# A change to a kernel

A Trainium2 kernel in raw Bass. Each change is traced through the code before it is run; then its result is given, and at the end why.

## The kernel

This version passes the check below. Parts that the changes do not touch are left out, as marked.

~~~python
import itertools
from contextlib import ExitStack
import numpy as np
import concourse.bass as bass
from concourse import mybir
ALU = mybir.AluOpType
ACT = mybir.ActivationFunctionType
F32 = mybir.dt.float32
BF16 = mybir.dt.bfloat16
I32 = mybir.dt.int32
X_AXIS = mybir.AxisListType.X
PSUM_BANK = 512
P = 128
D = 256
DC = D // P
CTX = 12544
TILE = 7
# ... lines 18 to 34 left out
    def sb(self, name, shape, dt=F32):
        return self.mem.enter_context(self.nc.sbuf_tensor(f"{self.name}_{name}", shape, dt))
# ... lines 37 to 83 left out
    def link(ins):
        count[0] += 1
        ins.then_inc(sem, 1)
        eng.wait_ge(sem, count[0])
# ... lines 88 to 93 left out
def spread(ap, n):
    return ap.unsqueeze(2).to_broadcast([ap.shape[0], ap.shape[1], n])
def repeat(ap, n):
    return ap.unsqueeze(1).to_broadcast([ap.shape[0], n, ap.shape[1]])
def product(pe, out, pairs):
    for i, (lhs, rhs) in enumerate(pairs):
        last = pe.matmul(out, lhs, rhs, start=i == 0, stop=i == len(pairs) - 1)
    return last
def transposes(pe, out, src, ident, n):
    for c in range(n):
        last = pe.transpose(out[:, c, :], src[:, c * P:(c + 1) * P], ident)
    return last
def idle_products(pe, K, bank, n):
    for _ in range(n):
        pe.matmul(bank[:, 0:2 * P], K.ident, K.idle, start=True, stop=True)
def norm_buffers(st, tag):
    return st.sb(f"{tag}_stats", [P, 6]), st.sb(f"{tag}_mv", [P, 4])
def norm_vector(dve, link, st, tag, x, out, bufs, eps=LN_EPS):
# ... lines 112 to 124 left out
def softmax_vector(dve, link, st, tag, src, e, small, scale, mask=None, meanwhile=None):
    heads, n = e.shape[1], e.shape[2]
    if mask is not None:
        link(dve.scalar_tensor_tensor(out=e, in0=src, scalar=scale, in1=repeat(mask, heads),
                                      op0=ALU.mult, op1=ALU.add))
# ... lines 130 to 141 left out
    act.activation(e, e, ACT.Exp, scale=scale).then_inc(st(f"{tag}_exp"), 1)
# ... lines 143 to 151 left out
HELD = SLOT_LAG + 1
# ... lines 153 to 155 left out
class Quantise:
    def __init__(self, st, K, name, tag, first, pieces):
        self.st, self.K, self.name, self.tag, self.pieces = st, K, name, tag, pieces
# ... lines 159 to 163 left out
    def some(self, dve, count):
# ... lines 165 to 186 left out
def stage_slots(nc, K, T):
    with Stage(nc, "slots") as st:
        W = {**K.weights.parts("slots"), **K.weights.parts("gates")}
# ... lines 190 to 197 left out
        qT = st.sb("qT", [P, DC, P])
        qkT = st.sb("qkT", [P, DC, P])
# ... lines 200 to 205 left out
        small = st.sb("small", [P, 8])
        top = st.sb("top", [P, HELD, TILE])
        bias = st.sb("bias", [P, HELD, TILE])
        total = st.sb("total", [P, HELD, TILE])
        weight = st.sb("weight", [P, HELD, TILE])
        square = chunks(K.weights.beyond("patt", TILE * D), D)
# ... lines 212 to 216 left out
        mm = st.psum("mm", 2)
# ... lines 218 to 221 left out
        qT_mm, qkT_mm = two(mm[:, 512:512 + D]), two(mm[:, 512 + D:1024])
# ... lines 223 to 230 left out
        with nc.Block() as block:
# ... lines 232 to 322 left out
            def _(act):
                norm_scalar(act, st, "ln", lnb)
                def exponentials(n):
                    g, b, a = n % GROUPS, n % 2, n % HELD
                    act.wait_ge(st("bias"), n + 1)
                    for t in range(TILE):
                        last = act.activation(probs[:, a, t], sc[b][:, t], ACT.Exp, bias=bias[:, a, t:t + 1],
                                              scale=K.rinv[:, g * TILE + t:g * TILE + t + 1], accum_out=total[:, a, t:t + 1])
                    last.then_inc(st("exp"), 1)
                def squares(g):
# ... lines 333 to 361 left out
            def _(dve):
# ... lines 363 to 386 left out
                def squares(g):
# ... lines 388 to 408 left out
                    dve.tensor_copy(qT[:, :], qT_mm).then_inc(st("qT"), 1)
# ... lines 410 to 462 left out
def maxima_vector(dve, st, tag, src, top, groups):
    per = top.shape[1] // groups
    for g in range(groups):
        some = slice(g * per, (g + 1) * per)
        dve.wait_ge(st(f"{tag}_scores"), g + 1)
        dve.tensor_reduce(top[:, some], src[:, some], X_AXIS, ALU.max, negate=True).then_inc(st(f"{tag}_top"), 1)
def copies_vector(dve, st, tag, out, src, groups):
    per = out.shape[1] // groups
    for g in range(groups):
        some = slice(g * per, (g + 1) * per)
# ... lines 473 to 477 left out
        last = pe.transpose(out[:, h], e[:, h], K.ident)
# ... lines 479 to 482 left out
        for hd in range(4 * g, 4 * g + 4):
# ... lines 484 to 509 left out
def stage_pattention(nc, K, T):
    with Stage(nc, "patt") as st:
        W0 = K.weights.parts("patt")
        W = {n: chunks(ap, 4 * D if n == "fk" else D) for n, ap in W0.items() if n != "head_mask"}
# ... lines 514 to 520 left out
        qT = st.sb("qT", [P, DC, P])
# ... lines 522 to 528 left out
        small = st.sb("small", [P, 2, 16])
# ... lines 530 to 533 left out
        mm = st.psum("mm", 4)
# ... lines 535 to 553 left out
        with nc.Block() as block:
# ... lines 555 to 558 left out
            def _(act):
# ... lines 560 to 569 left out
                def copy_up(n):
                    c, o, bank = lots[n]
# ... lines 572 to 579 left out
                for j in range(2):
                    act.activation(ef[:, j * 512:(j + 1) * 512], f_sc[:, j * 512:(j + 1) * 512], ACT.Exp, bias=top["f"][:, 2:3],
                                   accum_out=root[:, j:j + 1]).then_inc(st("f_exp"), 1)
# ... lines 583 to 586 left out
            def _(pe):
# ... lines 588 to 599 left out
                def turn_up(n):
                    c, o, bank = lots[n]
# ... lines 602 to 697 left out
                dve.tensor_scalar(qT[:, :], qT_mm, HEAD16 ** -0.5, None, ALU.mult).then_inc(st("qT"), 1)
# ... lines 699 to 740 left out
        W = K.weights.parts("quant")
# ... lines 742 to 750 left out
        small = st.sb("small", [P, 4])
# ... lines 752 to 837 left out
class CtxAttention:
    def __init__(self, st, K, T, scale, qT, early, pad=None, load_rows=False):
        self.load_rows, self.early = load_rows, early
        self.st, self.K, self.T, self.scale, self.qT, self.pad = st, K, T, scale, qT, pad
# ... lines 842 to 848 left out
        self.turned = st.psum("turned", 2)
# ... lines 850 to 852 left out
        st = self.st
# ... lines 854 to 867 left out
        st, K = self.st, self.K
# ... lines 869 to 908 left out
    def scalar(self, act):
        st = self.st
        def exponentials(g):
# ... lines 912 to 916 left out
            act.activation(self.e[:, g % 2], src, ACT.Exp, bias=run[:, 1:2], scale=self.scale if self.pad is None else 1.0,
                           accum_out=run[:, 4:5]).then_inc(st("exp"), 1)
            act.activation(run[:, 3:4], run[:, 2:3], ACT.Exp).then_inc(st("decay"), 1)
        def copy(g):
            act.wait_ge(st("turned_mm"), g + 1)
            if g >= 2:
                act.wait_ge(st("attended"), g - 1)
            act.copy(self.eT[:, g % 2, 4:TILE], self.eT_mm[:, 4:TILE]).then_inc(st("turned_act"), 1)
# ... lines 925 to 930 left out
    def vector(self, dve):
        st, acc = self.st, self.acc
        link = linked(dve, st("flash_step"))
# ... lines 934 to 955 left out
        def copy(g):
            dve.wait_ge(st("turned_mm"), g + 1)
            if g >= 2:
                dve.wait_ge(st("attended"), g - 1)
            dve.tensor_copy(self.eT[:, g % 2, 0:4], self.eT_mm[:, 0:4]).then_inc(st("turned_dve"), 1)
# ... lines 961 to 987 left out
        W = K.weights.parts("padded")
# ... lines 989 to 996 left out
        mm = st.psum("mm", 1)
# ... lines 998 to 1053 left out
        mm = st.psum("mm", 1)
# ... lines 1055 to 1084 left out
def stage_folded_attention(nc, K, T):
    with Stage(nc, "folded") as st:
        W = K.weights.parts("fold")
# ... lines 1088 to 1094 left out
        qT = st.sb("qT", [P, DC, P])
# ... lines 1096 to 1099 left out
        small = st.sb("small", [P, 3, 16])
        lnb = norm_buffers(st, "ln")
        sc = st.psum("scores", 4)
        mm = st.psum("mm", 4)
# ... lines 1104 to 1110 left out
        with nc.Block() as block:
# ... lines 1112 to 1122 left out
            def _(act):
# ... lines 1124 to 1132 left out
                def copy(g):
                    act.wait_ge(st("sdpa_probsT_mm"), g + 1)
                    act.copy(prT[:, 4 * g:4 * g + 4], headsT[:, 4 * g:4 * g + 4]).then_inc(st("sdpa_probsT"), 1)
# ... lines 1136 to 1189 left out
            def _(dve):
# ... lines 1191 to 1201 left out
                dve.tensor_scalar(qT[:, :], T_mm[:, 0], HEAD16 ** -0.5, None, ALU.mult).then_inc(st("qT"), 1)
                for c in range(DC):
                    dve.tensor_tensor(kblk[:, c], repeat(T_mm[:, 1, c], 8), spread(W["head_mask"], P), ALU.mult).then_inc(st("kblk"), 1)
                maxima_vector(dve, st, "sdpa", heads, small[:, 0, :], 4)
                link(dve.tensor_tensor(K.x, K.x, W["bo"], ALU.add))
                for g in range(4):
                    some = slice(4 * g, 4 * g + 4)
                    dve.wait_ge(st("sdpa_exp"), g + 1)
                    link(dve.reciprocal(small[:, 2, some], small[:, 1, some]))
                    dve.tensor_tensor(pr[:, some], pr[:, some], spread(small[:, 2, some], P), ALU.mult).then_inc(st("sdpa_probs"), 1)
# ... lines 1212 to 1223 left out
QUARTERS, QUARTER = 4, 32
SLOT = SLOT_W1 + SLOT_W2
class ExpertRing:
# ... lines 1227 to 1229 left out
        self.w2 = [place[:, SLOT_W1:SLOT_W1 + SLOT_W2].rearrange("p (a c n) -> p a c n", a=2, n=D) for place in places]
# ... lines 1231 to 1237 left out
    def fetch_w2(self, eng, p, halves=range(2)):
        for a in halves:
            eng.dma_start(self.w2[p % SLOTS][:, a], self.T["moe_w2"][2 * p + a].rearrange("(c p) f -> p c f", p=P)).then_inc(self.w2_in[self.turn(p)[0]], 16)
# ... lines 1241 to 1244 left out
def stage_experts(nc, K, T):
    with Stage(nc, "moe") as st:
        W = K.weights.parts("moe")
        wg = chunks(W["wg"], EXPERTS)
        w1, w2 = K.ring.w1, K.ring.w2
# ... lines 1250 to 1255 left out
        small = st.sb("small", [P, 8])
# ... lines 1257 to 1264 left out
        mm = st.psum("mm", 1)
# ... lines 1266 to 1270 left out
        turned = st.psum("turned", 1)
        y_mm = st.psum("y", 1)[:, 0:D]
        with nc.Block() as block:
# ... lines 1274 to 1288 left out
            def _(act):
                norm_scalar(act, st, "ln", lnb)
                act.wait_ge(st("shifted"), 1)
                act.activation(g[:, :], g[:, :], ACT.Exp, accum_out=small[:, 1:2]).then_inc(st("exp"), 1)
                act.wait_ge(st("sent_mm"), 1)
                act.copy(back[:, :], wide[:, :].rearrange("p (e k) -> p e k", k=P)).then_inc(st("back"), 1)
                for p in range(COUPLES):
# ... lines 1296 to 1298 left out
                    act.copy(hiddenT[:, p % 2].rearrange("p k a s -> p (k a s)"), turned[:, :]).then_inc(st("hiddenT"), 1)
                root_table(act, K)
            @block.tensor
            def _(pe):
# ... lines 1303 to 1307 left out
                product(pe, gate_mm, [(hT[:, c], wg[:, c]) for c in range(DC)]).then_inc(st("gate_mm"), 1)
# ... lines 1309 to 1366 left out
            def _(dve):
# ... lines 1368 to 1374 left out
                dve.tensor_scalar(g[:, :], gate_mm, small[:, 0:1], None, ALU.subtract).then_inc(st("shifted"), 1)
# ... lines 1376 to 1423 left out
class Ring:
    def __init__(self, st):
        self.st, self.place, self.count = st, {}, {"act": 0, "dve": 0}
# ... lines 1427 to 1452 left out
    def bank(self, item):
# ... lines 1454 to 1465 left out
def stage_cross_heads(nc, K, T):
    with Stage(nc, "cross") as st:
        W = K.weights.parts("cross")
# ... lines 1469 to 1496 left out
        def bank(item):
# ... lines 1498 to 1513 left out
        with nc.Block() as block:
# ... lines 1515 to 1536 left out
            def _(pe):
# ... lines 1538 to 1633 left out
                product(pe, sc[:, 2 * PSUM_BANK:2 * PSUM_BANK + D], [(oT[:, c], wo[:, c]) for c in range(DC)]).then_inc(st("y_mm"), 1)
            @block.scalar
            def _(act):
                norm_scalar(act, st, "ln", lnb)
                def store(item):
                    if ring.user(item) == "act":
                        src, dst = (stored_keys if item[0] == "keys" else stored_values)(item)
                        ring.await_filled(act, item)
                        act.copy(dst, src).then_inc(st("emptied_act"), 1)
                def copy(u, t):
                    item = ("turn", u, t)
                    if ring.user(item) == "act":
                        ring.await_filled(act, item)
                        if u >= 2:
                            act.wait_ge(st("attended"), u - 1)
                        act.copy(eT[:, u % 2, t], bank(item)).then_inc(st("emptied_act"), 1)
                def exponentials(u):
                    act.wait_ge(st("shift"), u + 1)
                    for j in range(SETS):
                        rows = s_buf[:, u % 2, j]
                        act.activation(rows, rows, ACT.Exp, bias=shift[:, u % 2, j:j + 1], scale=SCALE).then_inc(st("exp"), 1)
                for p in range(KEY_PIECES):
                    store(("keys", 0, p))
                for u in range(STEPS + 2):
# ... lines 1658 to 1664 left out
                    if u < STEPS:
                        exponentials(u)
                        if u % SETS == SETS - 1:
# ... lines 1668 to 1671 left out
                            act.activation(decay[:, :], spread(fell[:, :], COLS), ACT.Exp, scale=SCALE).then_inc(st("decay"), 1)
# ... lines 1673 to 1678 left out
            def _(dve):
# ... lines 1680 to 1699 left out
                def copy(u, t):
                    item = ("turn", u, t)
                    if ring.user(item) == "dve":
                        ring.await_filled(dve, item)
                        if u >= 2:
                            dve.wait_ge(st("attended"), u - 1)
                        dve.tensor_copy(eT[:, u % 2, t], bank(item)).then_inc(st("emptied_dve"), 1)
# ... lines 1707 to 1724 left out
                def shifts(u):
# ... lines 1726 to 1731 left out
                    if s == SETS - 1:
                        if g:
                            dve.wait_ge(st("decay"), g)
                        dve.tensor_tensor(fell[:, :], top[:, g % 2], top[:, 1 - g % 2], ALU.subtract).then_inc(st("fell"), 1)
                def add(g):
                    item = ("decay", g)
                    ring.await_filled(dve, item)
                    dve.tensor_tensor(acc[:, :], acc[:, :], bank(item), ALU.mult).then_inc(st("emptied_dve"), 1)
# ... lines 1740 to 1766 left out
HEADS4, HEAD64 = 4, 64
CONV, SHORT, LONG = 4, 5, 64
# ... lines 1769 to 1775 left out
VECTOR_LONG = 14
# ... lines 1777 to 1783 left out
def stage_delta(nc, K, T):
    with Stage(nc, "delta") as st:
        W = K.weights.parts("delta")
        wqkv = [chunks(W[n], D) for n in ("wq", "wk", "wv")]
        wb, w1, w2, wo = chunks(W["wb"], HEADS4), chunks(W["w1"], D), chunks(W["w2"], 4), chunks(W["wo"], D)
# ... lines 1789 to 1793 left out
        raw = st.sb("raw", [P, 3, DC, CONV - 1 + P])
# ... lines 1795 to 1798 left out
        qk = st.sb("qk", [P, 2, D])
# ... lines 1800 to 1805 left out
        norms = st.sb("norms", [P, 3, 8])
# ... lines 1807 to 1824 left out
        small = st.sb("small", [P, 2, HEADS4])
# ... lines 1826 to 1837 left out
        with nc.Block() as block:
# ... lines 1839 to 1842 left out
            def _(pe):
# ... lines 1844 to 1851 left out
                last.then_inc(st("qkv_mm"), 1)
                product(pe, b[0][:, D:D + HEADS4], [(hT[:, k], wb[:, k]) for k in range(DC)]).then_inc(st("beta_mm"), 1)
                fir_places = iter(enumerate(taps_in_turn))
                for n, (_, ac, k) in itertools.islice(fir_places, 3 * DC * CONV):
                    a, c = ac // DC, ac % DC
                    pe.wait_ge(st("raw"), a + 1)
# ... lines 1858 to 1884 left out
                qT, kT, kbT = T3[:, 0], T3[:, 1], T3[:, 2]
# ... lines 1886 to 1944 left out
                product(pe, b[3][:, D:2 * D], [(oT[:, c], wo[:, c]) for c in range(DC)]).then_inc(st("y_mm"), 1)
            @block.scalar
            def _(act):
# ... lines 1948 to 1951 left out
                def diagonal_some(count):
                    for n, (kind, c, k) in itertools.islice(diagonal_places, count):
                        if n >= DIAGONALS:
                            act.wait_ge(st("filtered"), n - DIAGONALS + 1)
                        act.activation(diagonals[:, n % DIAGONALS], K.ident, ACT.Copy, scale=taps_of[kind][:, c, k:k + 1]).then_inc(st("diagonal"), 1)
# ... lines 1957 to 1964 left out
                act.wait_ge(st("sumsq"), 1)
                act.activation(norms[:, 1, :], norms[:, 0, :], ACT.Sqrt).then_inc(st("lengths"), 1)
# ... lines 1967 to 1969 left out
                act.activation(temp[:, 2:3], temp[:, 1:2], ACT.Ln, bias=1.0).then_inc(st("log"), 1)
                act.wait_ge(st("msq"), 1)
                act.activation(stats[:, :, :, 3].rearrange("p h a -> p a h"), msq[:, :], ACT.Sqrt, scale=float(HEAD64)).then_inc(st("l2"), 1)
                for c in range(DC):
                    act.wait_ge(st("gate_mm"), c + 1)
                    act.activation(gateT[:, c].rearrange("p (h k) -> p h k", k=P), gate_in[c], ACT.Gelu, bias=W["b1"][:, c:c + 1]).then_inc(st("gateT"), 1)
                softmax_scalar(act, st, "mix", probs[:, :], 1.0)
                act.wait_ge(st("o_msq"), 1)
                act.activation(norms[:, 1, 0:4], norms[:, 0, 0:4], ACT.Sqrt).then_inc(st("o_rms"), 1)
                root_table(act, K)
            @block.gpsimd
            def _(pool):
                pool.memset(raw[:, :, :, 0:CONV - 1], 0.0).then_inc(st("raw_zero"), 1)
                pool.memset(vT[:, :, 0:PAD], 0.0).then_inc(st("v_zero"), 1)
            @block.vector
            def _(dve):
# ... lines 1986 to 1989 left out
                dve.wait_ge(st("qkv_mm"), 1)
# ... lines 1991 to 1993 left out
                for a in range(3):
                    dve.tensor_copy(raw[:, a, :, CONV - 1:], two(b[1 + a][:, 0:D])).then_inc(st("raw"), 1)
# ... lines 1996 to 2002 left out
                dve.memset(marks[:, 1:2], 0.0).then_inc(st("sumsq"), 1)
# ... lines 2004 to 2007 left out
                dve.wait_ge(st("lengths"), 1)
# ... lines 2009 to 2012 left out
                dve.tensor_tensor(heads_of(kb[:, :]), heads_of(qk[:, 1]), spread(beta[:, :], HEAD64), ALU.mult).then_inc(st("unit"), 1)
# ... lines 2014 to 2019 left out
                def tap_some(count):
                    for kind, c, k in itertools.islice(tap_places, count):
                        length, total = (SHORT, short_sum[:, c]) if kind == "short" else (VECTOR_LONG, long_sum[:, :])
# ... lines 2023 to 2036 left out
                def squares(part, rows):
# ... lines 2038 to 2051 left out
                dve.tensor_tensor(E[:, 1], A[:, 1], repeat(joinT[:, 1], HEADS4), ALU.mult).then_inc(st("E"), 1)
                link(dve.tensor_tensor(inv[:, 0], A[:, 0], repeat(join[:, 0], HEADS4), ALU.mult))
                link(dve.tensor_tensor(inv[:, 1], A[:, 1], repeat(joinT[:, 0], HEADS4), ALU.mult))
                dve.tensor_tensor(inv[:, 0], ident4, inv[:, 0], ALU.subtract).then_inc(st("inv"), 1)
                dve.tensor_tensor(inv[:, 1], ident4, inv[:, 1], ALU.subtract).then_inc(st("inv_rows"), 1)
                def edges(n):
                    dve.tensor_tensor(E[:, n % 2], A[:, 1], repeat(joinT[:, n], HEADS4), ALU.mult).then_inc(st("E"), 1)
                for n in range(1, LEVELS):
# ... lines 2060 to 2083 left out
                    dve.tensor_tensor(inv[:, 0], inv[:, 0], two(b[5][:, :]), ALU.subtract).then_inc(st("inv"), 1)
                    dve.wait_ge(st("IEI_rows_mm"), n)
                    dve.tensor_tensor(inv[:, 1], inv[:, 1], two(b[6][:, :]), ALU.subtract).then_inc(st("inv_rows"), 1)
# ... lines 2087 to 2109 left out
                link(dve.tensor_scalar(bias2[:, :], W["b2"], temp[:, 5:6], None, ALU.mult))
# ... lines 2111 to 2116 left out
                flat = probs[:, :].rearrange("p h k -> p (h k)")
                link(dve.scalar_tensor_tensor(out=flat, in0=b[6][:, 0:16], scalar=temp[:, 5:6], in1=bias2[:, :], op0=ALU.mult, op1=ALU.add))
                link(dve.tensor_reduce(small[:, 0], probs[:, :], X_AXIS, ALU.max))
                dve.tensor_tensor(probs[:, :], probs[:, :], spread(small[:, 0], 4), ALU.subtract).then_inc(st("mix_shifted"), 1)
                dve.wait_ge(st("mix_exp"), 1)
                link(dve.tensor_reduce(small[:, 1], probs[:, :], X_AXIS, ALU.add))
                link(dve.reciprocal(small[:, 1], small[:, 1]))
                link(dve.scalar_tensor_tensor(out=probs[:, :], in0=probs[:, :], scalar=1.0 - 2 * FLOOR, in1=spread(small[:, 1], 4),
                                              op0=ALU.mult, op1=ALU.mult))
                link(dve.tensor_tensor(weights[:, :], probs[:, :].rearrange("p h a -> p a h"), floors[:, :].rearrange("p h a -> p a h"), ALU.add))
                link(dve.tensor_tensor(rows_of(slice(0, 4), zz), rows_of(slice(0, 4)), spread(flat3(weights[:, :]), HEAD64), ALU.mult))
# ... lines 2128 to 2130 left out
                link(dve.tensor_reduce(norms[:, 0, 0:4], heads_of(oo[:, :]), X_AXIS, ALU.add))
                dve.tensor_scalar(norms[:, 0, 0:4], norms[:, 0, 0:4], 1.0 / HEAD64, 1e-5, ALU.mult, ALU.add).then_inc(st("o_msq"), 1)
                link(dve.tensor_tensor(o[:, :], o[:, :], W["rms_w"], ALU.mult))
                dve.wait_ge(st("o_rms"), 1)
                link(dve.reciprocal(norms[:, 2, 0:4], norms[:, 1, 0:4]))
                dve.tensor_tensor(heads_of(o[:, :]), heads_of(o[:, :]), spread(norms[:, 2, 0:4], HEAD64), ALU.mult).then_inc(st("o"), 1)
                dve.wait_ge(st("oT_mm"), 1)
                dve.tensor_copy(oT[:, :], two(b[3][:, 0:D])).then_inc(st("oT"), 1)
                residual_vector(dve, st, K.x, b[3][:, D:2 * D], "y_mm")
LAYERS, HEADS8 = 2, 8
INNER = HEADS8 * HEAD64
IC = INNER // P
HID = int(D * 4 * 2 / 3)
# ... lines 2144 to 2150 stand in the diff
    def __init__(self, nc, T, rotary, layers):
        self.T, self.rotary, self.layers = T, rotary, layers
        self.arrived = [semaphore(nc, f"arrived_local{n}") for n in range(LAYERS)]
    def fetch(self, eng, n):
        if n == 0:
            eng.dma_start(self.rotary, self.T["w_rotary"]).then_inc(self.arrived[0], 16)
# ... lines 2157 to 2159 left out
def stage_local(nc, K, T):
    with Stage(nc, "local") as st:
        R = parts_of(K.local.rotary, ROTARY_SPEC)
        layers = [parts_of(K.local.layers[:, n], LOCAL_SPEC) for n in range(LAYERS)]
        layers = [(W, chunks(W["wqkv"], 3 * INNER), chunks(W["wo"], D), chunks(W["w1"], 2 * HPAD), chunks(W["w2"], D)) for W in layers]
        x = st.sb("x", [P, D])
        hT = st.sb("hT", [P, DC, P])
        v = st.sb("v", [P, INNER])
# ... lines 2168 to 2173 stand in the diff
        prT = st.sb("prT", [P, HEADS8, P])
        small = st.sb("small", [P, 3, HEADS8])
        o = st.sb("o", [P, INNER])
        oT = st.sb("oT", [P, IC, P])
        n2 = st.sb("n2", [P, D])
        n2T = st.sb("n2T", [P, DC, P])
        gel = st.sb("gel", [P, HC, P])
        hidT = st.sb("hidT", [P, HC, P])
        lnb = norm_buffers(st, "ln")
        ln2b = norm_buffers(st, "ln2")
        big = [st.psum(f"big{i}", 2) for i in range(3)]
        mm = [st.psum(f"mm{i}", 1) for i in range(2)]
        three = lambda ap: ap.rearrange("p (c k) -> p c k", k=P)
        with nc.Block() as block:
            @block.sync
            def _(sp):
                K.local.fetch(sp, 1)
                K.weights.fetch(sp, "mqa")
                K.weights.fetch_early(sp, "plain")
            @block.tensor
# ... lines 2194 to 2219 stand in the diff
                                         start=False, stop=c == IC - 1)
                        if c == IC - 1:
                            last.then_inc(st(f"sdpa{n}_scores"), 1)
                    idle_products(pe, K, big[2], 3)
                    def attend(g):
                        pe.wait_ge(st(f"sdpa{n}_probsT"), g + 1)
                        for c in range(IC):
                            hd = 2 * c + g
# ... lines 2228 to 2233 stand in the diff
                    attend(1).then_inc(st("o_mm"), 1)
                    pe.wait_ge(st("o"), n + 1)
                    transposes(pe, three(mm[0][:, :]), o, K.ident, IC).then_inc(st("oT_mm"), 1)
                    pe.wait_ge(st("oT"), n + 1)
# ... lines 2238 to 2243 stand in the diff
                    for half in (1, 0):
# ... lines 2245 to 2272 stand in the diff
                link = linked(dve, st("vector_step"))
                norm_vector(dve, link, st, "ln", K.x, x[:, :], lnb)
                link(dve.memset(hT[:, 1, 0:1], 0.0))
                for n, (W, *_) in enumerate(layers):
                    dve.wait_ge(st("xT_mm"), n + 1)
                    link(dve.tensor_copy(hT[:, 0], mm[0][:, 0:P]))
                    dve.tensor_copy(hT[:, 1, 1:P], mm[0][:, P:2 * P - 1]).then_inc(st("hT"), 1)
                    K.local.wait(dve, n)
                    HH = HEAD64 // 2
                    for a, (c, s, w) in enumerate((("cq", "sq", "qs"), ("ck", "sk", "ks"))):
# ... lines 2283 to 2309 stand in the diff
                    dve.wait_ge(st("o_mm"), n + 1)
                    dve.tensor_tensor(o[:, :].rearrange("p (c a d) -> p a c d", a=2, d=HEAD64), mm[1][:, :].rearrange("p (c a d) -> p a c d", a=2, d=HEAD64),
                                      small[:, 2, :].rearrange("p (a c) -> p a c", a=2).unsqueeze(3).to_broadcast([P, 2, IC, HEAD64]), ALU.mult).then_inc(st("o"), 1)
                    dve.wait_ge(st("oT_mm"), n + 1)
                    dve.tensor_copy(oT[:, :], three(mm[0][:, :])).then_inc(st("oT"), 1)
                    dve.wait_ge(st("wo_mm"), n + 1)
                    dve.tensor_tensor(x[:, :], x[:, :], mm[1][:, 0:D], ALU.add).then_inc(st("x_mid"), 1)
                    dve.wait_ge(st("x_mid"), n + 1)
                    link(dve.tensor_copy(n2[:, 0:P], x[:, 0:P]))
                    dve.wait_ge(st("shift_mm"), n + 1)
                    link(dve.tensor_copy(n2[:, P:D], mm[0][:, 0:P]))
                    link(dve.bn_stats(ln2b[0][:, :], n2[:, :]))
                    link(dve.bn_aggr(ln2b[1][:, 0:2], ln2b[0][:, :]))
# ... lines 2323 to 2342 stand in the diff
def stage_mqa(nc, K, T):
    with Stage(nc, "mqa") as st:
        W = K.weights.parts("mqa")
        wq, wkv, wo = chunks(W["wq"], MQA_HEADS * P), chunks(W["wkv"], 2 * P), chunks(W["wo"], D)
        h = st.sb("h", [P, D])
        hT = st.sb("hT", [P, DC, P])
        qT = st.sb("qT", [P, MQA_HEADS, P])
        kT = st.sb("kT", [P, P])
# ... lines 2351 to 2354 left out
        small = st.sb("small", [P, 3, MQA_HEADS])
        lnb = norm_buffers(st, "ln")
        q_mm, s_mm, t_mm = (st.psum(n, 2)[:, :].rearrange("p (h k) -> p h k", k=P) for n in ("q_mm", "s_mm", "t_mm"))
        mm = st.psum("mm", 1)
        mm2 = st.psum("mm2", 1)
        with nc.Block() as block:
# ... lines 2361 to 2364 left out
            def _(pe):
                for j in range(2):
                    pe.matmul(s_mm[:, 4 * j:4 * j + 4], K.ident, repeat(K.causal, 4), start=True, stop=False)
# ... lines 2368 to 2376 left out
                last.then_inc(st("qkv_mm"), 1)
# ... lines 2378 to 2405 left out
            def _(dve):
# ... lines 2407 to 2411 left out
                dve.wait_ge(st("qkv_mm"), 1)
# ... lines 2413 to 2416 left out
                dve.tensor_tensor(qT[:, :], qT[:, :], repeat(W["peT"], MQA_HEADS), ALU.add).then_inc(st("qkv"), 1)
                maxima_vector(dve, st, "sdpa", s_mm, small[:, 0, :], 2)
                for j in range(2):
                    some = slice(4 * j, 4 * j + 4)
                    dve.wait_ge(st("sdpa_exp"), j + 1)
                    link(dve.reciprocal(small[:, 2, some], small[:, 1, some]))
                    dve.tensor_tensor(pr[:, some], pr[:, some], spread(small[:, 2, some], P), ALU.mult).then_inc(st("sdpa_probs"), 1)
# ... lines 2424 to 2428 left out
H_EXPERTS, HSHARED, HROUTED = 8, 512, 256
SC, RC = HSHARED // P, HROUTED // P
PER = P // H_EXPERTS
ROUNDS = 2
# ... lines 2433 to 2435 left out
def stage_hashed(nc, K, T):
    with Stage(nc, "hashed") as st:
        W = K.weights.parts("hashed")
# ... lines 2439 to 2441 left out
        w2 = W["w2"].rearrange("p (e c n) -> p e c n", e=H_EXPERTS, c=RC)
# ... lines 2443 to 2449 left out
        hidT = st.sb("hidT", [P, ROUNDS * RC, QUARTERS, QUARTER])
# ... lines 2451 to 2453 left out
        mm, mm_s1, mm_s3, mm_hid, mm_hidT, mm_out, mm_y, mm_back = (st.psum(n, 1) for n in (
            "mm", "mm_s1", "mm_s3", "mm_hid", "mm_hidT", "mm_out", "mm_y", "mm_back"))
        three = lambda ap: ap.rearrange("p (c k) -> p c k", k=P)
# ... lines 2457 to 2460 left out
        with nc.Block() as block:
            @block.tensor
            def _(pe):
                pe.wait_ge(st("ln_done"), 1)
                transposes(pe, three(mm[:, 0:D]), h, K.ident, DC).then_inc(st("hT_mm"), 1)
# ... lines 2466 to 2484 left out
                pe.wait_ge(st("hidT"), 1)
# ... lines 2486 to 2492 left out
                product(pe, mm_y[:, 0:D], [(s1[:, c], sw2[:, c]) for c in range(SC)]).then_inc(st("shared_mm"), 1)
                pe.wait_ge(st("routed"), 1)
                product(pe, mm_back[:, 0:D], [(home[:, r], routed[:, r * D:(r + 1) * D]) for r in range(ROUNDS)]).then_inc(st("back_mm"), 1)
            @block.scalar
            def _(act):
                norm_scalar(act, st, "ln", lnb)
                act.wait_ge(st("hid_in"), 1)
                act.activation(hid[:, :], hid[:, :], ACT.Gelu).then_inc(st("hid"), 1)
                act.wait_ge(st("hidT_mm"), 1)
                act.copy(hidT[:, :].rearrange("p k j s -> p (k j s)"), mm_hidT[:, :]).then_inc(st("hidT"), 1)
# ... lines 2503 to 2505 left out
            def _(dve):
# ... lines 2507 to 2509 left out
                dve.tensor_copy(hT[:, :], three(mm[:, 0:D])).then_inc(st("hT"), 1)
# ... lines 2511 to 2516 left out
                dve.tensor_tensor(s1[:, :], three(mm_s1[:, :]), spread(W["sb1"], P), ALU.add).then_inc(st("s1_in"), 1)
                dve.wait_ge(K.route_in, 16)
                dve.wait_ge(st("hid_mm"), 1)
                dve.tensor_tensor(hid[:, :], mm_hid[:, :], R["b1"], ALU.add).then_inc(st("hid_in"), 1)
# ... lines 2521 to 2523 left out
                dve.tensor_tensor(routed[:, :], mm_out[:, :], R["b2"], ALU.add).then_inc(st("routed"), 1)
# ... lines 2525 to 2549 left out
def on_all(v):
    return np.broadcast_to(v.reshape(1, -1), (P, v.size))
def columns(v):
    return v.reshape(-1, P).T
# ... lines 2554 to 2557 left out
def layouts(a):
# ... lines 2559 to 2586 left out
    out["w_fold"] = packed(FOLD_SPEC, dict(wqkv=in_chunks(g("Wqkv").T), bqkv=on_all(g("bqkv")),
                                           bo=on_all(g("bo")), head_mask=(i // HEAD16 == np.arange(8)[None, :]).astype(f)))
    out["w_moe"] = packed(MOE_SPEC, dict(wg=in_chunks(a["L1_ffn_Wg"]), places=on_all(np.arange(PLACES, dtype=f))))
# ... lines 2590 to 2599 left out
    out["w_delta"] = packed(DELTA_SPEC, dict(
# ... lines 2601 to 2603 left out
        b1=columns(g("mlp_b1")), w2=in_chunks(g("mlp_w2")[:, [0, 1, 3, 2]]), b2=np.tile(on_all(g("mlp_b2")[[0, 1, 3, 2]]), (1, 4)), temp=on_all(g("logit_temp")), res=on_all(g("conv_res_logit")),
        rms_w=np.tile(on_all(g("rms_w")), (1, 4)), wo=in_chunks(g("Wo")), upper=(i <= j).astype(f),
        join=np.concatenate([m.astype(f) for m in joins], axis=1), joinT=np.concatenate([m.T.astype(f) for m in joins], axis=1)))
    g = lambda n: a["L2_ffn_" + n]
    pad_cols = lambda w: np.concatenate([w, np.zeros((w.shape[0], HPAD - HID), f)], axis=1)
    per_layer = []
    for n in range(LAYERS):
        w1, bias1, w2 = g("w1")[n], g("b1")[n], g("w2")[n]
        w1 = np.concatenate([pad_cols(w1[:, :HID]), pad_cols(w1[:, HID:])], axis=1)
# ... lines 2613 to 2619 stand in the diff
    freqs = np.tile(t[:, None] * (f(1.0) / f(10000.0) ** (half / f(HEAD64)))[None, :], (1, 2))
    growth = np.tile(((half + f(0.4 * HEAD64)) / f(1.4 * HEAD64))[None, :] ** ((t - P // 2) / f(P // 2))[:, None], (1, 2))
    sign = np.where(np.arange(HEAD64) < HEAD64 // 2, -1, 1).astype(f)[None, :]
    out["w_rotary"] = packed(ROTARY_SPEC, dict(cq=np.cos(freqs) * growth, sq=np.sin(freqs) * growth * sign,
                                               ck=np.cos(freqs) / growth, sk=np.sin(freqs) / growth * sign, shift=(i + 1 == j).astype(f)))
    g = lambda n: a["L3_attn_" + n]
# ... lines 2626 to 2628 left out
    out["w_mqa"] = packed(MQA_SPEC, dict(wq=in_chunks(g("Wq")), wkv=in_chunks(g("Wkv")), bq=columns(g("bq")), bk=columns(g("bkv")[:P]),
                                         bv=on_all(g("bkv")[P:]), peT=pe.T, wo=in_chunks(g("Wo"))))
    g = lambda n: a["L3_ffn_" + n]
    experts = lambda w: np.concatenate([in_chunks(m) for m in w], axis=1)
    out["w_hashed"] = packed(HASH_SPEC, dict(
        sw1=in_chunks(g("sw1")), sw3=in_chunks(g("sw3")), sw2=in_chunks(g("sw2")), sb1=columns(g("sb1")), sb3=columns(g("sb3")),
        sb2=on_all(g("sb2")), w1=experts(g("w1")), w2=experts(g("w2"))))
    by_quarter = lambda v: np.repeat(v.reshape(ROUNDS, QUARTERS, -1).transpose(1, 0, 2), QUARTER, axis=0).reshape(P, -1)
# ... lines 2637 to 2639 left out
    out["w_route"] = packed(ROUTE_SPEC, dict(b1=by_quarter(g("b1")), b2=by_quarter(g("b2")), home=home.astype(f).reshape(P, -1)))
# ... lines 2641 to 2647 left out
        def sb(name, shape, dt=F32):
            return keep.enter_context(nc.sbuf_tensor(name, shape, dt))
        K = Kept()
        out_written = semaphore(nc, "out_written")
        K.x = sb("x_kept", [P, D])[:, :]
        K.weights = Weights(nc, T, sb("weights_region", [P, REGION])[:, :])
        consts = sb("consts", [P, 3 * P])
        K.ident, K.causal, K.before = (consts[:, i * P:(i + 1) * P] for i in range(3))
        K.idle = consts[:, 0:2 * P]
        K.unused = sb("unused", [P, 1])[:, :]
# ... lines 2658 to 2706 left out
~~~

## The check

Each version is built for the chip and then run in the instruction-level simulator with its race detector on. The run must end, and the outputs must be finite and agree with the reference within bounds. A version can fail by a data race, a semaphore race, a deadlock, NaN or inf, wrong values, a read of memory that it has not written, or a refusal by the build. The simulator fills memory that was never written with NaN and refuses most reads of bytes that still belong to an earlier tile.

## Change 1, to the kernel above

~~~diff
--- before.py
+++ after.py
@@ -2144,7 +2144,7 @@
 HC = -(-HID // P)
 HPAD = HC * P
 LOCAL_SPEC = [("wqkv", DC * 3 * INNER), ("wo", IC * D), ("w1", DC * 2 * HPAD), ("w2", HC * D), ("b1", 2 * HC),
-              ("ln_g", D), ("ln_b", D), ("b2", D), ("qs", HEAD64), ("ks", HEAD64)]
+              ("ln_g", DC), ("ln_b", DC), ("b2", D), ("qs", HEAD64), ("ks", HEAD64)]
 ROTARY_SPEC = [("cq", HEAD64), ("sq", HEAD64), ("ck", HEAD64), ("sk", HEAD64), ("shift", P)]
 LOCAL_SCALE = 8.0
 class LocalWeights:
@@ -2168,6 +2168,8 @@
         qk = st.sb("qk", [P, 2, HEADS8, HEAD64])
         turned = st.sb("turned", [P, 2, HEADS8, HEAD64])
         norms = st.sb("norms", [P, 3, 16])
+        square = st.sb("square", [P, 2, HEADS8, HEAD64])
+        sharp = st.sb("sharp", [P, HEADS8])
         table = st.sb("table", [P, 4, HEAD64])
         qkT = st.sb("qkT", [P, 2, IC, P])
         pr = st.sb("pr", [P, HEADS8, P])
@@ -2194,26 +2196,29 @@
             def _(pe):
                 for n, (W, wqkv, wo, w1, w2) in enumerate(layers):
                     if n == 0:
+                        idle_products(pe, K, big[2], 4)
                         pe.wait_ge(st("ln_done"), 1)
                     else:
                         pe.wait_ge(st("layer"), n)
                     K.local.wait(pe, n)
                     transposes(pe, three(mm[0][:, 0:D]), x, K.ident, DC).then_inc(st("xT_mm"), 1)
                     pe.wait_ge(st("hT"), n + 1)
-                    for a in range(3):
+                    for a in (1, 0, 2):
                         product(pe, big[a // 2][:, (a % 2) * 512:(a % 2) * 512 + 512],
                                 [(hT[:, c], wqkv[:, c, a * INNER:(a + 1) * INNER]) for c in range(DC)]).then_inc(st("qkv_mm"), 1)
-                    pe.wait_ge(st("copied"), n + 1)
-                    for bank in range(2):
-                        pe.matmul(three(big[0][:, bank * 512:(bank + 1) * 512]), K.ident, repeat(K.causal, 4), start=True, stop=False)
-                    idle_products(pe, K, big[2], 16)
-                    pe.wait_ge(st("rotated"), n + 1)
-                    for a in range(2):
+                    idle_products(pe, K, big[2], 10)
+                    for a, ready in ((0, "q_rotated"), (1, "k_rotated")):
+                        pe.wait_ge(st(ready), n + 1)
                         for c in range(IC):
                             last = pe.transpose(big[2][:, (a * IC + c) * P:(a * IC + c + 1) * P],
                                                 qk[:, a].rearrange("p h d -> p (h d)")[:, c * P:(c + 1) * P], K.ident)
-                    last.then_inc(st("qkT_mm"), 1)
-                    pe.wait_ge(st("qkT"), 2 * n + 2)
+                        last.then_inc(st("qkT_mm"), 1)
+                        if a == 0:
+                            pe.wait_ge(st("squares"), 2 * n + 2)
+                            for bank in range(2):
+                                pe.matmul(three(big[0][:, bank * 512:(bank + 1) * 512]), K.ident, repeat(K.causal, 4), start=True, stop=False)
+                    pe.wait_ge(st("qT"), n + 1)
+                    pe.wait_ge(st("kT"), n + 1)
                     for hd in range(HEADS8):
                         rows, c = slice(HEAD64 * (hd % 2), HEAD64 * (hd % 2) + HEAD64), hd // 2
                         last = pe.matmul(big[0][:, (hd % 2) * 512 + c * P:(hd % 2) * 512 + (c + 1) * P], qkT[rows, 0, c], qkT[rows, 1, c],
@@ -2228,6 +2233,7 @@
                             last = pe.matmul(mm[1][:, hd * HEAD64:(hd + 1) * HEAD64], prT[:, g * IC + c],
                                              v[:, hd * HEAD64:(hd + 1) * HEAD64], start=True, stop=True)
                         return last
+                    pe.wait_ge(st("v"), n + 1)
                     turn_group(pe, K, st, f"sdpa{n}", three(big[1][:, :]), pr, 0, IC)
                     turn_group(pe, K, st, f"sdpa{n}", three(big[1][:, :]), pr, 1, IC)
                     attend(0)
@@ -2238,6 +2244,7 @@
                     product(pe, mm[1][:, 0:D], [(oT[:, c], wo[:, c]) for c in range(IC)]).then_inc(st("wo_mm"), 1)
                     pe.wait_ge(st("x_mid"), n + 1)
                     pe.matmul(mm[0][:, 0:P], R["shift"], x[:, P:D], start=True, stop=True).then_inc(st("shift_mm"), 1)
+                    idle_products(pe, K, big[2], 6)
                     pe.wait_ge(st("n2"), n + 1)
                     transposes(pe, three(mm[1][:, 0:D]), n2, K.ident, DC).then_inc(st("n2T_mm"), 1)
                     pe.wait_ge(st("n2T"), n + 1)
@@ -2245,28 +2252,37 @@
                         for j in range(HC):
                             cols = slice(half * HPAD + j * P, half * HPAD + (j + 1) * P)
                             last = product(pe, big[half][:, j * P:(j + 1) * P], [(w1[:, c, cols], n2T[:, c]) for c in range(DC)])
-                        last.then_inc(st("w1_mm"), 1)
-                    pe.wait_ge(st("hidT"), n + 1)
-                    product(pe, mm[0][:, 0:D], [(hidT[:, c], w2[:, c]) for c in range(HC)]).then_inc(st("w2_mm"), 1)
+                            last.then_inc(st("w1_mm"), 1)
+                    for c in range(HC):
+                        pe.wait_ge(st("hidT"), n * HC + c + 1)
+                        last = pe.matmul(mm[0][:, 0:D], hidT[:, c], w2[:, c], start=c == 0, stop=c == HC - 1)
+                    last.then_inc(st("w2_mm"), 1)
             @block.scalar
             def _(act):
                 norm_scalar(act, st, "ln", lnb)
                 for n, (W, *_) in enumerate(layers):
-                    act.wait_ge(st("sumsq"), n + 1)
-                    act.activation(norms[:, 1], norms[:, 0], ACT.Sqrt).then_inc(st("lengths"), 1)
+                    for a in (1, 0):
+                        act.wait_ge(st("qkv_mm"), 3 * n + 2 - a)
+                        act.activation(square[:, a].rearrange("p h d -> p (h d)"), big[0][:, a * 512:(a + 1) * 512], ACT.Square).then_inc(st("squares"), 1)
+                    act.wait_ge(st("qkv_mm"), 3 * n + 3)
+                    act.copy(v[:, :], big[1][:, 0:INNER]).then_inc(st("v"), 1)
+                    for a in (1, 0):
+                        act.wait_ge(st("sumsq"), 2 * n + 2 - a)
+                        act.activation(norms[:, 1, a * HEADS8:(a + 1) * HEADS8], norms[:, 0, a * HEADS8:(a + 1) * HEADS8], ACT.Sqrt).then_inc(st("lengths"), 1)
+                    act.wait_ge(st("qkT_mm"), 2 * n + 1)
+                    act.copy(qkT[:, 0], three(big[2][:, 0:512])).then_inc(st("qT"), 1)
                     for g in range(2):
                         act.wait_ge(st(f"sdpa{n}_top"), g + 1)
                         for hd in range(g * IC, (g + 1) * IC):
                             last = act.activation(pr[:, hd], big[0][:, hd * P:(hd + 1) * P], ACT.Exp, bias=small[:, 0, hd:hd + 1],
-                                                  accum_out=small[:, 1, hd:hd + 1])
+                                                  scale=sharp[:, hd:hd + 1], accum_out=small[:, 1, hd:hd + 1])
                         last.then_inc(st(f"sdpa{n}_exp"), 1)
                     act.wait_ge(st("var"), n + 1)
                     act.activation(ln2b[1][:, 3:4], ln2b[1][:, 2:3], ACT.Sqrt).then_inc(st("std"), 1)
-                    act.wait_ge(st("w1_mm"), 2 * n + 1)
                     K.local.wait(act, n)
                     for j in range(HC):
-                        last = act.activation(gel[:, j], big[1][:, j * P:(j + 1) * P], ACT.Gelu, bias=W["b1"][:, HC + j:HC + j + 1])
-                    last.then_inc(st("gelu"), 1)
+                        act.wait_ge(st("w1_mm"), 2 * HC * n + j + 1)
+                        act.activation(gel[:, j], big[1][:, j * P:(j + 1) * P], ACT.Gelu, bias=W["b1"][:, HC + j:HC + j + 1]).then_inc(st("gelu"), 1)
                 root_table(act, K)
             @block.vector
             def _(dve):
@@ -2283,27 +2299,37 @@
                         link(dve.tensor_tensor(table[:, 2 * a], R[c], W[w], ALU.mult))
                         link(dve.tensor_tensor(table[:, 2 * a + 1, 0:HH], R[s][:, 0:HH], W[w][:, HH:], ALU.mult))
                         link(dve.tensor_tensor(table[:, 2 * a + 1, HH:], R[s][:, HH:], W[w][:, 0:HH], ALU.mult))
-                    dve.wait_ge(st("qkv_mm"), 3 * n + 3)
                     flat = lambda t: t[:, :].rearrange("p a h d -> p (a h) d")
-                    both = big[0][:, :].rearrange("p (h d) -> p h d", d=HEAD64)
-                    dve.tensor_copy(flat(qk), both).then_inc(st("copied"), 1)
-                    link(dve.tensor_copy(v[:, :], big[1][:, 0:INNER]))
-                    dve.wait_ge(st("copied"), n + 1)
-                    link(dve.tensor_tensor(flat(turned), flat(qk), flat(qk), ALU.mult))
-                    dve.tensor_reduce(norms[:, 0], flat(turned), X_AXIS, ALU.add).then_inc(st("sumsq"), 1)
-                    dve.wait_ge(st("lengths"), n + 1)
-                    link(dve.tensor_scalar(norms[:, 1], norms[:, 1], 1e-12, None, ALU.max))
-                    link(dve.reciprocal(norms[:, 2], norms[:, 1]))
-                    link(dve.tensor_tensor(flat(qk), flat(qk), spread(norms[:, 2], HEAD64), ALU.mult))
-                    for a in range(2):
-                        link(dve.tensor_tensor(turned[:, a, :, 0:HH], qk[:, a, :, HH:], repeat(table[:, 2 * a + 1, 0:HH], HEADS8), ALU.mult))
-                        link(dve.tensor_tensor(turned[:, a, :, HH:], qk[:, a, :, 0:HH], repeat(table[:, 2 * a + 1, HH:], HEADS8), ALU.mult))
-                        link(dve.tensor_tensor(qk[:, a], qk[:, a], repeat(table[:, 2 * a], HEADS8), ALU.mult))
-                    dve.tensor_tensor(flat(qk), flat(qk), flat(turned), ALU.add).then_inc(st("rotated"), 1)
-                    dve.wait_ge(st("qkT_mm"), n + 1)
-                    dve.tensor_scalar(qkT[:, 0], three(big[2][:, 0:512]), LOCAL_SCALE, None, ALU.mult).then_inc(st("qkT"), 1)
-                    dve.tensor_copy(qkT[:, 1], three(big[2][:, 512:1024])).then_inc(st("qkT"), 1)
-                    maxima_vector(dve, st, f"sdpa{n}", three(big[0][:, :]), small[:, 0, :], 2)
+                    def rotate(a):
+                        raw = big[0][:, a * 512:(a + 1) * 512].rearrange("p (h d) -> p h d", d=HEAD64)
+                        dve.tensor_tensor(turned[:, a, :, 0:HH], raw[:, :, HH:], repeat(table[:, 2 * a + 1, 0:HH], HEADS8), ALU.mult)
+                        dve.tensor_tensor(turned[:, a, :, HH:], raw[:, :, 0:HH], repeat(table[:, 2 * a + 1, HH:], HEADS8), ALU.mult)
+                        link(dve.tensor_tensor(qk[:, a], raw, repeat(table[:, 2 * a], HEADS8), ALU.mult))
+                        return dve.tensor_tensor(qk[:, a], qk[:, a], turned[:, a], ALU.add)
+                    def sum_squares(a):
+                        dve.wait_ge(st("squares"), 2 * n + 2 - a)
+                        dve.tensor_reduce(norms[:, 0, a * HEADS8:(a + 1) * HEADS8], square[:, a], X_AXIS, ALU.add).then_inc(st("sumsq"), 1)
+                    dve.wait_ge(st("qkv_mm"), 3 * n + 1)
+                    rotate(1).then_inc(st("k_turned"), 1)
+                    sum_squares(1)
+                    dve.wait_ge(st("qkv_mm"), 3 * n + 2)
+                    rotate(0).then_inc(st("q_rotated"), 1)
+                    dve.wait_ge(st("lengths"), 2 * n + 1)
+                    link(dve.tensor_scalar(norms[:, 1, HEADS8:], norms[:, 1, HEADS8:], 1e-12, None, ALU.max))
+                    link(dve.reciprocal(norms[:, 2, HEADS8:], norms[:, 1, HEADS8:]))
+                    dve.wait_ge(st("k_turned"), n + 1)
+                    dve.tensor_tensor(qk[:, 1], qk[:, 1], spread(norms[:, 2, HEADS8:], HEAD64), ALU.mult).then_inc(st("k_rotated"), 1)
+                    sum_squares(0)
+                    dve.wait_ge(st("qkT_mm"), 2 * n + 2)
+                    dve.tensor_copy(qkT[:, 1], three(big[2][:, 512:1024])).then_inc(st("kT"), 1)
+                    dve.wait_ge(st("lengths"), 2 * n + 2)
+                    link(dve.tensor_scalar(norms[:, 1, 0:HEADS8], norms[:, 1, 0:HEADS8], 1e-12, 1.0 / LOCAL_SCALE, ALU.max, ALU.mult))
+                    link(dve.reciprocal(sharp[:, :].rearrange("p (a c) -> p c a", a=2), norms[:, 1, 0:HEADS8].rearrange("p (c a) -> p c a", a=2)))
+                    for g in range(2):
+                        some = slice(g * IC, (g + 1) * IC)
+                        dve.wait_ge(st(f"sdpa{n}_scores"), g + 1)
+                        link(dve.tensor_reduce(small[:, 0, some], three(big[0][:, :])[:, some], X_AXIS, ALU.max, negate=True))
+                        dve.tensor_tensor(small[:, 0, some], small[:, 0, some], sharp[:, some], ALU.mult).then_inc(st(f"sdpa{n}_top"), 1)
                     copies_vector(dve, st, f"sdpa{n}", prT, three(big[1][:, :]), 2)
                     dve.wait_ge(st(f"sdpa{n}_exp"), 2)
                     link(dve.reciprocal(small[:, 2, :], small[:, 1, :]))
@@ -2323,20 +2349,23 @@
                     dve.tensor_scalar(ln2b[1][:, 2:3], ln2b[1][:, 1:2], LN_EPS, None, ALU.add).then_inc(st("var"), 1)
                     dve.wait_ge(st("std"), n + 1)
                     link(dve.reciprocal(ln2b[1][:, 2:3], ln2b[1][:, 3:4]))
-                    link(dve.tensor_scalar(n2[:, :], n2[:, :], ln2b[1][:, 0:1], ln2b[1][:, 2:3], ALU.subtract, ALU.mult))
-                    link(dve.tensor_tensor(n2[:, :], n2[:, :], W["ln_g"], ALU.mult))
-                    dve.tensor_tensor(n2[:, :], n2[:, :], W["ln_b"], ALU.add).then_inc(st("n2"), 1)
+                    dve.tensor_scalar(n2[:, :], n2[:, :], ln2b[1][:, 0:1], ln2b[1][:, 2:3], ALU.subtract, ALU.mult).then_inc(st("n2"), 1)
                     dve.wait_ge(st("n2T_mm"), n + 1)
-                    dve.tensor_copy(n2T[:, :], three(mm[1][:, 0:D])).then_inc(st("n2T"), 1)
-                    dve.wait_ge(st("w1_mm"), 2 * n + 2)
-                    link(dve.tensor_tensor(hidT[:, :], three(big[0][:, 0:HPAD]), spread(W["b1"][:, 0:HC], P), ALU.add))
-                    dve.wait_ge(st("gelu"), n + 1)
-                    dve.tensor_tensor(hidT[:, :], hidT[:, :], gel[:, :], ALU.mult).then_inc(st("hidT"), 1)
+                    for c in range(DC):
+                        last = dve.tensor_scalar(n2T[:, c], mm[1][:, c * P:(c + 1) * P], W["ln_g"][:, c:c + 1], W["ln_b"][:, c:c + 1], ALU.mult, ALU.add)
+                    last.then_inc(st("n2T"), 1)
+                    link(dve.tensor_tensor(x[:, :], x[:, :], W["b2"], ALU.add))
+                    if n == LAYERS - 1:
+                        link(dve.tensor_tensor(K.x, K.x, x[:, :], ALU.add))
+                    for j in range(HC):
+                        dve.wait_ge(st("w1_mm"), 2 * HC * n + HC + j + 1)
+                        dve.wait_ge(st("gelu"), HC * n + j + 1)
+                        dve.scalar_tensor_tensor(out=hidT[:, j], in0=big[0][:, j * P:(j + 1) * P], scalar=W["b1"][:, j:j + 1], in1=gel[:, j],
+                                                 op0=ALU.add, op1=ALU.mult).then_inc(st("hidT"), 1)
                     dve.wait_ge(st("w2_mm"), n + 1)
-                    link(dve.tensor_tensor(x[:, :], x[:, :], mm[0][:, 0:D], ALU.add))
-                    dve.tensor_tensor(x[:, :], x[:, :], W["b2"], ALU.add).then_inc(st("layer"), 1)
+                    total = K.x if n == LAYERS - 1 else x[:, :]
+                    dve.tensor_tensor(total, total, mm[0][:, 0:D], ALU.add).then_inc(st("layer"), 1)
                     dve.wait_ge(st("layer"), n + 1)
-                link(dve.tensor_tensor(K.x, K.x, x[:, :], ALU.add))
 MQA_HEADS = 8
 MQA_SPEC = [("wq", DC * MQA_HEADS * P), ("wkv", DC * 2 * P), ("bq", MQA_HEADS), ("bk", 1), ("bv", P), ("peT", P),
             ("wo", MQA_HEADS * D)]
@@ -2613,7 +2642,7 @@
         b1 = np.concatenate([pad_cols(bias1[None, :HID]), pad_cols(bias1[None, HID:])], axis=1)[0]
         per_layer.append(packed(LOCAL_SPEC, dict(
             wqkv=in_chunks(g("wqkv")[n]), wo=in_chunks(g("wo")[n]), w1=in_chunks(w1), w2=in_chunks(pad_cols(w2.T).T), b1=columns(b1),
-            ln_g=on_all(g("ln_g")[n]), ln_b=on_all(g("ln_b")[n]), b2=on_all(g("b2")[n]), qs=on_all(g("q_scale")[n]), ks=on_all(g("k_scale")[n]))))
+            ln_g=columns(g("ln_g")[n]), ln_b=columns(g("ln_b")[n]), b2=on_all(g("b2")[n]), qs=on_all(g("q_scale")[n]), ks=on_all(g("k_scale")[n]))))
     out["w_local"] = np.stack(per_layer)
     half = np.arange(0, HEAD64, 2, dtype=f)
     t = np.arange(P, dtype=f)
~~~

### Trace

1. The diff in order.
- LOCAL_SPEC: `ln_g`, `ln_b` go from D to DC columns.
- New SBUF buffers: `square` [P,2,8,64] and `sharp` [P,8], 4,128 bytes per partition.
- PE: QKV order becomes (1,0,2); waits on `q_rotated`, `k_rotated`, `squares`, `qT`, `kT`, `v`; idle products into `big[2]`; `w1_mm` increments per 128-column piece; w2 waits on `hidT` per chunk.
- ACT: squares from `big[0]`, copy of `v`, two square roots, copy of q's transpose, Exp with `scale=sharp`, Gelu per piece.
- DVE: `rotate` reads PSUM directly, sums of squares are split, the q norm moves into `sharp`, LN affine comes after the transpose, hidT is per piece, K.x is summed early.
- Layouts: `columns` for `ln_g`, `ln_b`.

2. QKV counts. PE increments `qkv_mm` to 3n+1 for a=1 (`big[0]` columns 512..1023, bank 1), 3n+2 for a=0 (bank 0), and 3n+3 for a=2 (`big[1]` bank 0). ACT waits 3n+2-a: 3n+1 for k, 3n+2 for q. DVE waits 3n+1, then 3n+2. For n=1 the values are 4, 5, 6. They match.

3. Can `rotate` read `turned` too early? Its first two instructions carry no semaphore, while the third is linked. VectorE is a strict FIFO and the third's completion is awaited before the add, so both `turned` writes have an awaited later instruction behind them. k's add increments `k_turned`, awaited before the scaling multiply.

4. Could the handshakes cycle? ACT: squares k, squares q, v, sqrt k (sumsq 2n+1), sqrt q (2n+2), then qT (qkT_mm 2n+1). DVE: rotate k, sum k, rotate q, lengths 2n+1, scale k, sum q, qkT_mm 2n+2, kT, lengths 2n+2. PE: q_rotated, q transposes, squares 2n+2, mask products, k_rotated, k transposes, qT, kT. Sum q is issued before DVE waits for either transpose or the second length, so every wait has an earlier producer. No cycle forms.

5. Is `big[0]` overwritten by the mask product while still read? PE has `pe.wait_ge(st("squares"), 2 * n + 2)` for ACT's reads, and `q_rotated`, which follows both rotations on DVE. Both readers are done.

6. `big[1]` and `big[2]`. `pe.wait_ge(st("v"), n + 1)` stands before `turn_group` overwrites v's PSUM. q's transposes fill `big[2]` bank 0 and k's fill bank 1, so ACT's qT copy and PE's k writes use different banks. The ten idle products precede q's transposes on PE; the six later ones follow scores, which awaited qT and kT.

7. Head order of `sharp`. Scores of hd=2c+a stand at a*4+c. The output view `p (a c) -> p c a` puts element (c,a) at a*4+c; the input view reads 2c+a. hd=3 gives slot 5 on both sides. The value is 1/(max(|q|,1e-12)/8) = 8/|q|, and the bias is the negated maximum times it. The mask is now scaled too; its size is set in left-out lines, but zeros for allowed entries are unaffected.

8. LN affine. After the transpose the partition is feature c*128+p, and `columns` gives that layout; `W["ln_g"][:, c:c+1]` is a [P,1] scalar. `n2T` is released after the second chunk's write, with the first earlier in the same FIFO. Legal and correct.

9. Residual. The last layer gives K.x + (x + b2) + w2 product, equal to the old sum. PE's shift product read x before `shift_mm`, awaited before x is altered.

10. MLP counts: HID = 682, HC = 6, HPAD = 768. Half 1 sets `w1_mm` to 12n+1..12n+6, half 0 to 12n+7..12n+12. Gelu waits 12n+j+1 and hidT waits 12n+6+j+1. For n=1, j=5 these are 18 and 24, which match. `hidT` ends at 6 and 12 as PE expects.

11. Which banks are in use at those counts? Pieces 0..3 of `big[1]` are columns 0..511, all in one 2 KiB bank; pieces 4 and 5 are in the next. At `w1_mm` = 1 ACT may run `act.activation(gel[:, j], big[1][:, j * P:(j + 1) * P], ACT.Gelu, ...)` on piece 0. PE has no wait after `last.then_inc(st("w1_mm"), 1)` and goes straight on to piece 1, columns 128..255 of the same bank, on the same 128 partitions. Does anything hold PE back? Inside `for half in (1, 0)` there is no wait on `gelu`. The pairs (read piece 0, write 1), (1,2), (2,3) and (4,5) are unordered. Before the change ACT waited `2 * n + 1`, after the whole half.

12. The same holds in half 0. DVE's `scalar_tensor_tensor` reads piece j of `big[0]` after 12n+6+j+1 and gelu 6n+j+1, while PE may be writing piece j+1 of that bank. Column ranges are disjoint, but the Trainium skill's PSUM page says a TensorE write and another engine's access to one bank and quadrant at once collide even at disjoint columns; the hardware neither stalls nor arbitrates.

13. QKV region again: after `qkv_mm` 3n+1 ACT's Square and DVE's `rotate(1)` both read `big[0]` bank 1, with no order between them. The same pair exists on bank 0 at 3n+2. The Trainium skill counts two different engines' reads on one bank and quadrant as a collision too. This comes earlier in the run, though both sides only read.

14. Do the printed old handovers share a bank? Scores are released at c=3 of hd=6, with only hd=7 (bank 1) left; copies go in groups of four heads, one bank; Exp and maxima split by bank. They keep engines on separate banks. The new piecewise handovers leave that arrangement.

15. Remaining reuse across layers: `square`, `v`, `gel`, `hidT`, `qkT` are rewritten in layer 1 only after counts that follow `layer`. Reads of new buffers have writers: ACT for `square`, DVE for `sharp`. Operands are legal: one PSUM tensor input per DVE instruction. The SBUF total cannot be formed from the printed lines.

16. Weighing: arithmetic, counts and waits hold, and neither deadlock nor wrong values arises. The fault is unordered access by two engines to one PSUM bank: first ACT and DVE reads of `big[0]`, then, more plainly, ACT or DVE reads against PE writes in the w1 pieces. A race report for a PSUM bank conflict is forecast. The doubt is whether the detector judges by bank or by bytes; by bytes the version would pass.

Verdict before the run: it fails with a data race (chance of passing: 42 in 100).

### Result

The version failed with a data race.

~~~text
PsumBankConflict: PSUM bank conflict (core 0): Activation READ(local_big0) and the earlier DVE READ(local_big0) both use PSUM bank 1, partitions 0-31, and nothing orders them: the earlier instruction is DVE instruction #2578 and engine Activation is only synchronized with DVE instructions through #2569.
Prior Instruction I-16200 : DVE TensorTensor out=[dt.float32@local_qk_set+512:[[1024, 128], [1, 512]]] in=[dt.float32@local_big0_set+512:[[1024, 128], [1, 512]], dt.float32@local_table_set+128:[[256, 128], [0, 8], [1, 64]]] op=AluOpType.mult  update:S[local_vector_step]++1
Current Instruction I-16092 : ACT Activation wait:S[local_qkv_mm]>=1 out=[dt.float32@local_square_set+512:[[1024, 128], [1, 512]]] in=[dt.float32@local_big0_set+512:[[1024, 128], [1, 512]], 0, 1, 0] func=ActivationFunctionType.Square  update:S[local_squares]++1
~~~

## Trying a fix

Step 13 found this: the message's Activation `Square` and DVE instruction #2578, `rotate(1)`'s third multiply, both read `local_big0` bank 1, with Activation synchronized only through #2569. The repair also gives q the missing order, and ends the piecewise w1 handovers of steps 11 and 12 inside a bank.

~~~diff
--- before.py
+++ after.py
@@ -2264,4 +2264,5 @@
                     for a in (1, 0):
                         act.wait_ge(st("qkv_mm"), 3 * n + 2 - a)
+                        act.wait_ge(st("k_turned" if a else "q_rotated"), n + 1)
                         act.activation(square[:, a].rearrange("p h d -> p (h d)"), big[0][:, a * 512:(a + 1) * 512], ACT.Square).then_inc(st("squares"), 1)
                     act.wait_ge(st("qkv_mm"), 3 * n + 3)
@@ -2282,5 +2283,5 @@
                     K.local.wait(act, n)
                     for j in range(HC):
-                        act.wait_ge(st("w1_mm"), 2 * HC * n + j + 1)
+                        act.wait_ge(st("w1_mm"), 2 * HC * n + min(HC, (j * P // PSUM_BANK + 1) * (PSUM_BANK // P)))
                         act.activation(gel[:, j], big[1][:, j * P:(j + 1) * P], ACT.Gelu, bias=W["b1"][:, HC + j:HC + j + 1]).then_inc(st("gelu"), 1)
                 root_table(act, K)
@@ -2359,5 +2360,5 @@
                         link(dve.tensor_tensor(K.x, K.x, x[:, :], ALU.add))
                     for j in range(HC):
-                        dve.wait_ge(st("w1_mm"), 2 * HC * n + HC + j + 1)
+                        dve.wait_ge(st("w1_mm"), 2 * HC * n + HC + min(HC, (j * P // PSUM_BANK + 1) * (PSUM_BANK // P)))
                         dve.wait_ge(st("gelu"), HC * n + j + 1)
                         dve.scalar_tensor_tensor(out=hidT[:, j], in0=big[0][:, j * P:(j + 1) * P], scalar=W["b1"][:, j:j + 1], in1=gel[:, j],
~~~

Each `Square` now follows all three PSUM reads of its `rotate`. DVE needs only the k square before it rotates q, so no cycle forms. The w1 waits become 12n+4 and 12n+6, then 12n+10 and 12n+12: PE has left a bank before ACT or DVE reads it. No buffer or semaphore is added. The other bank handovers printed are ordered; the remaining risk is a second fault in the reworked stage that the first report hid. Chance of passing: 88 in 100.

The patched version passed the check.

The run confirms that the three waits together satisfy the check; none was tested alone, and the patched version was not run on a chip. They cure the fault, giving up the overlap of `Square` with its own `rotate` and piecewise starts within a w1 bank. The forecast's "DVE needs only the k square" omits `dve.wait_ge(st("qkv_mm"), 3 * n + 2)`. `k_turned` and `q_rotated` also cover the SBUF add; ordering through the third read suffices.

## Why change 1 failed

Two engines must not use one PSUM bank and quadrant at once, two reads included, as the Trainium skill's PSUM page states. Before the change DVE alone read the q and k products, and each w1 half was released whole. On a chip, that page reports, overlapping ScalarE and VectorE reads raise `PSUM_COLLISION` and mostly return wrong data (this kernel on a chip: not run).

The trace in hindsight. The forecast was right. Step 13 decided it, and step 16 puts that pair ahead of the w1 pieces. The doubt in step 16, bank or bytes, is settled for two reads: this checker refuses them on one bank when nothing orders them. The message does not show disjoint columns, on which steps 11 and 12 rely for PE writes; that fault was not reached in the failing run, and the patched version no longer has it, since its waits cover 4 pieces or all 6. Step 7 rested partly on left-out lines for the mask's size.

To carry over. When a change lets two engines read matmul results straight from PSUM, or hands a bank over in pieces, list every engine that each count releases, and the producer if it goes on writing there, and look for an order between any two on the same bank and quadrant, two readers included.
